# Computing the six attention score vectors on the vector engine from weights already loaded, with the attention columns broadcast through DRAM into idle G space

A Trainium2 kernel in raw Bass, reviewed for correctness before it was run.

## The reference

~~~python
import numpy as np
import jax
import jax.numpy as jnp
def _softmax(x, axis=-1):
    return jax.nn.softmax(x, axis=axis)
def _gelu(x):
    return jax.nn.gelu(x, approximate=True)
def _silu(x):
    return jax.nn.silu(x)
def _sigmoid(x):
    return jax.nn.sigmoid(x)
def _layernorm(x, axis=-1, eps=1e-05):
    m = jnp.mean(x, axis=axis, keepdims=True)
    v = jnp.var(x, axis=axis, keepdims=True)
    return (x - m) / jnp.sqrt(v + eps)
def _scatter_add(tgt, idx, src, axis=0):
    return tgt.at[idx].add(src)
def _segment_sum(src, seg, n):
    return jax.ops.segment_sum(src, seg, n)
kernel_name = 'mk_adj_preln_d4_adj_r2_9d6167'
def setup_inputs(seed: int=0):
    np.random.seed(seed)
    _w = jnp.asarray
    def _rec_inputs():
        import jax
        import jax.numpy as jnp
        _gk = jax.random.key(seed)
        x = -0.000929 + 1 * jax.random.normal(jax.random.fold_in(_gk, 1), (4096, 128), jnp.float32)
        _a = jax.random.bernoulli(jax.random.fold_in(_gk, 2), 0.000488281, (4096, 4096))
        _a = jnp.logical_or(_a, jnp.swapaxes(_a, -1, -2))
        _a = jnp.logical_or(_a, jnp.eye(4096, dtype=bool))
        _af = _a.astype(jnp.float32)
        _af = _af * jax.random.uniform(jax.random.fold_in(_gk, 3), (4096, 4096), jnp.float32, 0.05, 1)
        adj = _af
        return (x, adj)
    x, adj = _rec_inputs()
    def _L0_gnn_setup():
        import jax, jax.numpy as jnp
        import numpy as np
        N = 4096
        H = 128
        key = jax.random.key(seed)
        k_x, k_A, k_W = jax.random.split(key, 3)
        x = jax.random.normal(k_x, (N, H), dtype=jnp.float32)
        A = jax.random.uniform(k_A, (N, N), dtype=jnp.float32)
        alpha = jnp.array([0.5], dtype=jnp.float32)
        bound = 1.0 / np.sqrt(H)
        W = jax.random.uniform(k_W, (H, H), dtype=jnp.float32, minval=-bound, maxval=bound)
        b = jnp.zeros((H,), dtype=jnp.float32)
        t = jnp.zeros((1,), dtype=jnp.float32)
        return {'t': t, 'x': x, 'A': A, 'alpha': alpha, 'W': W, 'b': b}
    _L0_gnn_all = _L0_gnn_setup()
    _L0_gnn_in = {k: v for k, v in _L0_gnn_all.items() if k in ('t', 'alpha', 'W', 'b')}
    del _L0_gnn_all
    def _L1_gnn_setup():
        import jax, jax.numpy as jnp
        import numpy as np
        K = 2
        NEG = -9000000000000000.0
        N, C, CO = (3072, 128, 128)
        def _ln(x, g, b, eps=1e-05):
            m = x.mean(-1, keepdims=True)
            v = ((x - m) ** 2).mean(-1, keepdims=True)
            return (x - m) / jnp.sqrt(v + eps) * g + b
        key = jax.random.key(seed)
        ks = jax.random.split(key, 6)
        x = jax.random.normal(ks[0], (N, C), jnp.float32)
        adj = (jax.random.uniform(ks[1], (N, N)) < 0.01).astype(jnp.float32)
        ff0_w = jax.random.normal(ks[2], (K, C, C), jnp.float32) / np.float32(np.sqrt(C))
        ff1_w = jax.random.normal(ks[3], (K, CO, C), jnp.float32) / np.float32(np.sqrt(C))
        attn_w = jax.random.normal(ks[4], (K, 2 * C), jnp.float32) / np.float32(np.sqrt(2 * C))
        return dict(x=x, adj=adj, ff0_w=ff0_w, ff1_w=ff1_w, attn_w=attn_w, g1=jnp.ones((C,), jnp.float32), b1=jnp.zeros((C,), jnp.float32), g2=jnp.ones((C,), jnp.float32), b2=jnp.zeros((C,), jnp.float32))
    _L1_gnn_all = _L1_gnn_setup()
    _L1_gnn_in = {k: v for k, v in _L1_gnn_all.items() if k in ('ff0_w', 'ff1_w', 'attn_w', 'g1', 'b1', 'g2', 'b2')}
    del _L1_gnn_all
    def _L2_gnn_setup():
        import jax, jax.numpy as jnp
        import numpy as np
        N, D = (4096, 128)
        EDGE_P = 0.004
        NEG = -9000000000000000.0
        LRELU_ALPHA = 0.2
        key = jax.random.key(seed)
        k1, k2, k3, k4, k5 = jax.random.split(key, 5)
        inputs = jax.random.normal(k1, (N, D), jnp.float32)
        adj = (jax.random.uniform(k2, (N, N)) < EDGE_P).astype(jnp.float32)
        idx = jnp.arange(N)
        adj = adj.at[idx, idx].set(1.0)
        cmt_weight = jax.random.normal(k3, (N,), jnp.float32)
        W = jax.random.normal(k4, (D, D), jnp.float32) / np.sqrt(D)
        a = jax.random.normal(k5, (2 * D,), jnp.float32) / np.sqrt(2.0 * D)
        return {'inputs': inputs, 'adj': adj, 'cmt_weight': cmt_weight, 'W': W, 'a': a}
    _L2_gnn_all = _L2_gnn_setup()
    _L2_gnn_in = {k: v for k, v in _L2_gnn_all.items() if k in ('cmt_weight', 'W', 'a')}
    del _L2_gnn_all
    def _L3_gnn_setup():
        import jax, jax.numpy as jnp
        import numpy as np
        N, E, D = (4096, 4096, 128)
        key = jax.random.key(seed)
        k1, k2 = jax.random.split(key)
        X = jax.random.normal(k1, (N, D), dtype=jnp.float32)
        H = jax.random.uniform(k2, (N, E), dtype=jnp.float32)
        return {'X': X, 'H': H}
    _L3_gnn_all = _L3_gnn_setup()
    _L3_gnn_in = {k: v for k, v in _L3_gnn_all.items() if k in ()}
    del _L3_gnn_all
    return {'x': x, 'adj': adj, 'L0_gnn_t': _L0_gnn_in['t'], 'L0_gnn_alpha': _L0_gnn_in['alpha'], 'L0_gnn_W': _L0_gnn_in['W'], 'L0_gnn_b': _L0_gnn_in['b'], 'L1_gnn_ff0_w': _L1_gnn_in['ff0_w'], 'L1_gnn_ff1_w': _L1_gnn_in['ff1_w'], 'L1_gnn_attn_w': _L1_gnn_in['attn_w'], 'L1_gnn_g1': _L1_gnn_in['g1'], 'L1_gnn_b1': _L1_gnn_in['b1'], 'L1_gnn_g2': _L1_gnn_in['g2'], 'L1_gnn_b2': _L1_gnn_in['b2'], 'L2_gnn_cmt_weight': _L2_gnn_in['cmt_weight'], 'L2_gnn_W': _L2_gnn_in['W'], 'L2_gnn_a': _L2_gnn_in['a']}
def reference(x, adj, L0_gnn_t, L0_gnn_alpha, L0_gnn_W, L0_gnn_b, L1_gnn_ff0_w, L1_gnn_ff1_w, L1_gnn_attn_w, L1_gnn_g1, L1_gnn_b1, L1_gnn_g2, L1_gnn_b2, L2_gnn_cmt_weight, L2_gnn_W, L2_gnn_a):
    import jax
    import jax.numpy as jnp
    def _L0_gnn_ref(t, x, A, alpha, W, b):
        import jax, jax.numpy as jnp
        import numpy as np
        N = 4096
        H = 128
        a = alpha[0]
        A_prime = a * A
        diag = jnp.diagonal(A_prime) + (1.0 - a)
        A_prime = A_prime.at[jnp.arange(N), jnp.arange(N)].set(diag)
        out_degree = A_prime.sum(axis=1)
        inv_deg = jnp.where(out_degree == 0.0, 0.0, 1.0 / out_degree)
        x = inv_deg[:, None] * A_prime @ x
        x = x @ W.T + b
        return jax.nn.relu(x)
    def _L1_gnn_ref(x, adj, ff0_w, ff1_w, attn_w, g1, b1, g2, b2):
        import jax, jax.numpy as jnp
        import numpy as np
        K = 2
        NEG = -9000000000000000.0
        N, C, CO = (3072, 128, 128)
        def _ln(x, g, b, eps=1e-05):
            m = x.mean(-1, keepdims=True)
            v = ((x - m) ** 2).mean(-1, keepdims=True)
            return (x - m) / jnp.sqrt(v + eps) * g + b
        n, c = x.shape
        co = ff1_w.shape[1]
        x_norm = _ln(x, g1, b1)
        mask = (adj > 0) | jnp.eye(n, dtype=bool)
        h_next = jnp.zeros((n, co), x.dtype)
        for i in range(K):
            h = x_norm @ ff0_w[i].T
            s_src = h @ attn_w[i, :c]
            s_dst = h @ attn_w[i, c:]
            e = jax.nn.leaky_relu(s_src[:, None] + s_dst[None, :])
            e = jnp.where(mask, e, jnp.float32(NEG))
            atten = jax.nn.softmax(e, axis=1)
            att = atten @ h + x
            att = _ln(att, g2, b2)
            h_next = h_next + jax.nn.elu(att @ ff1_w[i].T) / K
        return h_next
    def _L2_gnn_ref(inputs, adj, cmt_weight, W, a):
        import jax, jax.numpy as jnp
        import numpy as np
        N, D = (4096, 128)
        EDGE_P = 0.004
        NEG = -9000000000000000.0
        LRELU_ALPHA = 0.2
        Wh = inputs @ W
        f_src = Wh @ a[:D]
        f_dst = Wh @ a[D:]
        e = jax.nn.leaky_relu(f_src[:, None] + f_dst[None, :], LRELU_ALPHA)
        e = jnp.where(adj > 0, e, NEG)
        att = jax.nn.softmax(e, axis=-1)
        return jax.nn.relu(att @ Wh)
    def _L3_gnn_ref(X, H):
        import jax, jax.numpy as jnp
        import numpy as np
        N, E, D = (4096, 4096, 128)
        msg = jnp.matmul(H.T, X)
        inv_deg = 1.0 / H.sum(axis=0)
        inv_deg = jnp.where(jnp.isinf(inv_deg), 0.0, inv_deg)
        return msg * inv_deg[:, None]
    h = jnp.maximum(_layernorm(x, axis=-1), 0.0)
    x = x + _L0_gnn_ref(L0_gnn_t, h, adj, L0_gnn_alpha, L0_gnn_W, L0_gnn_b)
    h = jnp.maximum(_layernorm(x, axis=-1), 0.0)
    x = x + _L1_gnn_ref(h, adj, L1_gnn_ff0_w, L1_gnn_ff1_w, L1_gnn_attn_w, L1_gnn_g1, L1_gnn_b1, L1_gnn_g2, L1_gnn_b2)
    h = jnp.maximum(_layernorm(x, axis=-1), 0.0)
    x = x + _L2_gnn_ref(h, adj, L2_gnn_cmt_weight, L2_gnn_W, L2_gnn_a)
    h = jnp.maximum(_layernorm(x, axis=-1), 0.0)
    x = x + _L3_gnn_ref(h, adj)
    return x
_drawn_inputs = setup_inputs
def setup_inputs(seed=0):
    import zlib
    import numpy as np
    out = dict(_drawn_inputs(seed))
    spreads = {'L0_gnn_b': (0.0, 0.1),
     'L1_gnn_g1': (1.0, 0.2),
     'L1_gnn_b1': (0.0, 0.1),
     'L1_gnn_g2': (1.0, 0.2),
     'L1_gnn_b2': (0.0, 0.1)}
    factors = {}
    for name, (base, spread) in spreads.items():
        noise = np.random.default_rng([zlib.crc32(name.encode()), seed]).standard_normal(out[name].shape)
        drawn = base * np.exp(spread * noise) if base else spread * noise
        out[name] = jnp.asarray(drawn.astype(out[name].dtype))
    for name, factor in factors.items():
        out[name] = (out[name] * factor).astype(out[name].dtype)
    return out
~~~

## The kernel before

This version passed the check below.

Parts that the change does not touch are left out, as marked.

~~~python
from contextlib import ExitStack
import concourse.bass as bass
from concourse import mybir
P = 128
ALU = mybir.AluOpType
ACT = mybir.ActivationFunctionType
F32 = mybir.dt.float32
U8 = mybir.dt.uint8
AX_X = mybir.AxisListType.X
EPS = 1e-5
class Steps:
    def __init__(self, eng, sem):
        self.eng, self.sem, self.done, self.extra = eng, sem, 0, None
    def mark(self, ins):
        ins.then_inc(self.sem, 1)
        self.done += 1
    def wait(self):
        self.eng.wait_ge(self.sem, self.done if self.extra is None else self.extra + self.done)
    def then(self, ins):
        self.mark(ins)
        self.wait()
    def enter(self, turn, per_turn):
# ... lines 23 to 26 left out
def graph_layers(nc, x, adj, adj_t, diag, alpha, w0_t, bias0, ff0, ff0_t, ff1_t, attn, g1, b1, g2, b2,
                 w2, w2_t, a2, out, inputs1):
    N, D = x.shape
    T = N // P
    Q = 4
    S = T // Q
    QC = S * P
    DW = D + 1
    PW = D + 4
    HEADS = 2
    BANK = 512
    NB = (S + 2) // 3
    HALF = S // 2
    FIRST = 8
    RING, IDLE, SUMS, MASK = 0, 4, 5, 6
    HOMES = [0, 1, 2, 3, IDLE, MASK + 3, MASK + 4, MASK + 5, MASK + 6, MASK + 7, 0, 1, 2, 3, IDLE, SUMS, MASK + 6, MASK + 7,
             0, 1, 2, 3, IDLE, SUMS, 0, 1, 2, 3, IDLE, SUMS, 0, 1]
    DEEP = 32
    EDGE = (2, 3, 0, 1)
    EB = len(EDGE)
    SPARE = 2
    BLOCKED = (2, 3)
    ASIDE = 2
    WEIGHTS = 14
    WARM = 6
    with ExitStack() as ctx:
        def sb(name, shape, dt=F32):
            return ctx.enter_context(nc.sbuf_tensor(name, shape, dt))
        def sem(name):
            return ctx.enter_context(nc.semaphore(name))
        mask = sb("mask", [P, T * N], U8)
        X = sb("X", [P, T, D])
        G = sb("G", [P, 2, T, DW])
        ring = sb("ring", [P, 5, QC])
        U = sb("U", [P, S * DW])
        V = sb("V", [P, S, D])
        ident = sb("ident", [P, P])
        given_blocks = nc.dram_tensor("given_blocks", (P, T * P), U8, kind="Internal").ap()
        given_rows = nc.dram_tensor("given_rows", (3, N), F32, kind="Internal").ap()
        dot_rows = nc.dram_tensor("dot_rows", (4 * P,), F32, kind="Internal").ap()
        raw_rows = nc.dram_tensor("raw_rows", (2, QC), F32, kind="Internal").ap()
        ff1T = sb("ff1T", [P, HEADS, D])
        score1 = sb("score1", [P, T, 4])
        score2 = sb("score2", [P, T, 2])
        norms = sb("norms", [P, 4, T])
        stats = sb("stats", [P, S, 6])
        mean = sb("mean", [P, S])
        parts = sb("parts", [P, 3, S])
        var = sb("var", [P, S])
        dev = sb("dev", [P, S])
        scale = sb("scale", [P, S])
        shift = sb("shift", [P, S])
        cols = sb("cols", [P, 32])
        rq = sb("rq", [P, S])
        inv = sb("inv", [P, S])
        zero = sb("zero", [P, S])
        centre = ring[:, 0, 0:P]
        E = [ring[:, i, :] for i in range(EB)]
        spare = ring[:, 4, :]
# ... lines 86 to 91 left out
        bias0_b = spare[:, D:2 * D]
        back_w = [spare[:, 2 * D + h * DW:2 * D + (h + 1) * DW] for h in range(HEADS)]
        o = 2 * D + HEADS * DW
        qcol = spare[:, o:o + 4]
        o += 4
        ff0raw = [spare[:, o + h * D:o + (1 + h) * D] for h in range(HEADS)]
        affine = ff0raw[1]
        w2raw = spare[:, o + 2 * D:o + 3 * D]
        dot_w = [w0T] + [spare[:, o + i * D:o + (i + 1) * D] for i in range(3)]
        proj2 = spare[:, o:o + D + 2]
        mean2 = spare[:, o + D + 2:o + 2 * D + 2]
        v_second = spare[:, o + 3 * D + 2 * S:o + 3 * D + 2 * S + T]
        fold, later = [spare[:, o + 3 * D + i * S:o + 3 * D + (i + 1) * S] for i in range(2)]
        stream3 = mask[:, 0:DEEP * QC * 4].bitcast(F32).rearrange("p (s c) -> p s c", c=QC)
        stream0 = mask[:, (Q - 1) * T * QC:].bitcast(F32).rearrange("p (s c) -> p s c", c=QC)
        U3 = U[:, :].rearrange("p (s d) -> p s d", d=DW)
        flat = U[:, 0:S * D]
        g1c, b1c, g2c, b2c, alphac, restc, top, bigc, wbias, vbias = [cols[:, i:i + 1] for i in range(10)]
        twice, apart, squares = [parts[:, i, :] for i in range(3)]
        attnc = cols[:, 10:16]
        qv = cols[:, 16:22]
        hpart = [cols[:, 22 + c:23 + c] for c in range(2)]
        hmean = cols[:, 24:25]
        sfall = hpart[0]
        seen = cols[:, 25:26]
        first_top, fall, vfix, wfix = [cols[:, i:i + 1] for i in range(26, 30)]
        warm = {ACT.Sqrt: cols[:, 30:31], ACT.Exp: cols[:, 31:32]}
        acc = ctx.enter_context(nc.psum_tensor("acc", [P, NB, BANK], F32))
        turn = ctx.enter_context(nc.psum_tensor("turn", [P, 2 * BANK], F32))
        mix = ctx.enter_context(nc.psum_tensor("mix", [P, NB, BANK], F32))
        mixed = mix[:, 0:2, :].rearrange("p b c -> p (b c)")
        mixed3 = mixed.rearrange("p (s d) -> p s d", d=D)
        one = mix[:, 2, 0:P]
        U2 = U[:, 0:QC].rearrange("p (c i) -> p c i", c=2)
        acc2 = acc[:, 0:2, :]
        SLOPE = {1: 0.01, 2: 0.01, 3: 0.2}
        rank = {1: score1[:, :, 0], 2: score1[:, :, 1], 3: score2[:, :, 0]}
        row = {1: score1[:, :, 2], 2: score1[:, :, 3], 3: score2[:, :, 1]}
        EARLY = T - S
        early_top = {1: 1, 3: 4}
        late_top = {1: 2, 2: 3, 3: 5}
        kept_rows = {1: 2, 3: 4}
        def idle(g, part):
            return G[:, g, part * S:(part + 1) * S, :].rearrange("p s d -> p (s d)")[:, 0:QC]
        rows_home = {(1, 0): idle(0, 0), (1, 1): idle(0, 3), (1, 2): idle(0, 2), (1, 3): idle(0, 3),
                     (2, 0): idle(1, 0), (2, 1): idle(1, 1), (2, 2): idle(1, 2), (2, 3): idle(1, 3),
                     (3, 0): idle(0, 0), (3, 1): idle(0, 1), (3, 2): idle(0, 2), (3, 3): idle(0, 3)}
        late_home = {1: idle(0, 1), 3: idle(0, 3)}
        fixes = {1: 1, 3: 2}
        def set_aside(h, p):
            return h == 3 and p < 3 * Q + ASIDE
        def kept_turned(q):
            return idle(1, q)
        x_first, centre_made = sem("x_first"), sem("centre_made")
        xt_kept, x_centred = sem("xt_kept"), sem("x_centred")
        x_loaded = [sem(f"x_loaded{q}") for q in range(Q)]
        w0_loaded, weights_loaded, w2_loaded = sem("w0_loaded"), sem("weights_loaded"), sem("w2_loaded")
        saved, back, stored = sem("saved"), sem("back"), sem("stored")
        last_made, last_summed = sem("last_made"), sem("last_summed")
        deep_loaded = [sem(f"deep_loaded{i}") for i in range(DEEP)]
        first_loaded = [sem(f"first_loaded{i}") for i in range(FIRST)]
        consts_made, dve_step = sem("consts_made"), sem("dve_step")
        own_kept, own_back = sem("own_kept"), sem("own_back")
        affine_made, back_summed, back_placed = sem("affine_made"), sem("back_summed"), sem("back_placed")
        norms_scaled, rows_back = sem("norms_scaled"), sem("rows_back")
        fold_kept = sem("fold_kept")
        qv_summed, qv2_placed = sem("qv_summed"), sem("qv2_placed")
        f_var, f_dev, f_scale, f_norm = sem("f_var"), sem("f_dev"), sem("f_scale"), sem("f_norm")
        f2_var, f2_dev, f2_scale, f2_in = sem("f2_var"), sem("f2_dev"), sem("f2_scale"), sem("f2_in")
        h_turned, h_wide, h_projected, h_placed = sem("h_turned"), sem("h_wide"), sem("h_projected"), sem("h_placed")
        dots_written, dots_loaded = sem("dots_written"), sem("dots_loaded")
        f_turned, f_wide, f_projected, f_placed = sem("f_turned"), sem("f_wide"), sem("f_projected"), sem("f_placed")
        top_placed, top_spread, bias_made, row_shifted = sem("top_placed"), sem("top_spread"), sem("bias_made"), sem("row_shifted")
        rq_shifted, fix_made = sem("rq_shifted"), sem("fix_made")
        v_made, w_made, r_made = sem("v_made"), sem("w_made"), sem("r_made")
        g_scaled = [sem(f"g_scaled{part}") for part in range(Q)]
        half_summed, mean_ready, mean_spread, mean_kept = sem("half_summed"), sem("mean_ready"), sem("mean_spread"), sem("mean_kept")
        fall_made, fold_made, fixed_v, fixed_w = sem("fall_made"), sem("fold_made"), sem("fixed_v"), sem("fixed_w")
        acc_paused = [sem(f"acc_paused{b}") for b in range(NB - 1)]
        acc_scaled = sem("acc_scaled")
        rows_turned, rows_ready, rows_written = sem("rows_turned"), sem("rows_ready"), sem("rows_written")
        rows_loaded = {at: sem(f"rows_loaded{at[0]}{at[1]}") for at in rows_home if at not in ((1, 0), (3, 0))}
        raw_written, raw_loaded, rows_kept = sem("raw_written"), sem("raw_loaded"), sem("rows_kept")
        mask_made, slot_used, e_made, e_used, deep_used = sem("mask_made"), sem("slot_used"), sem("e_made"), sem("e_used"), sem("deep_used")
        acc_summed = [sem(f"acc_summed{b}") for b in range(NB)]
# ... lines 177 to 190 left out
        def edges(h, q):
            first = fixed(q) and q == 0
            if h == 1 and first:
                return [E[2], E[3], idle(0, SPARE), E[0], E[1]]
            if h == 3:
                return [E[0], E[1], idle(0, SPARE), E[2], E[3]] if first else [E[2], E[3], E[0], E[1]]
            return E
        def deep(q, k):
# ... lines 199 to 217 left out
        LAST = (slice(0, S // 2), slice(S // 2, S - 1), slice(S - 1, S))
# ... lines 219 to 246 left out
        def beside(hooks, more):
            assert not hooks.keys() & more.keys()
            return hooks | more
        def quarters(eng, first, last, body, steps=None, per_turn=0):
            with eng.Fori(first, last + 1) as q:
                if steps:
# ... lines 253 to 260 left out
        def _(sp):
# ... lines 262 to 272 left out
            def layer0(q, some=range(T)):
                L = FIRST
# ... lines 275 to 319 left out
            def write_raw(h):
                sp.wait_ge(f_placed, (Q if h == 1 else 2 * Q) + 1)
                sp.dma_start(raw_rows[fixes[h] - 1].rearrange("(s p) -> p s", p=P), row[h][:, 0:S],
                             allow_slow_non_contiguous=True).then_inc(raw_written, 16)
            def load_raw(h, home):
                sp.wait_ge(raw_written, 16 * fixes[h])
                sp.dma_start(home, raw_rows[fixes[h] - 1].partition_broadcast(P)).then_inc(raw_loaded, 16)
            layer0(1)
            layer0(2, range(FIRST))
# ... lines 329 to 335 left out
            load_raw(1, late_home[1])
            sp.wait_ge(f_placed, 2 * Q - 1)
            sp.dma_start(proj2[:, 0:D], w2).then_inc(w2_loaded, 16)
            def write_rows(h):
                sp.wait_ge(rows_ready, h)
# ... lines 341 to 387 left out
            sp.wait_ge(*all_summed(3, 0))
            load_rows(3, 2)
            sp.wait_ge(e_made, (2 * Q + 1) * T)
            load_rows(3, 3)
            layer3(0)
            quarters(sp, 1, Q - 1, layer3)
            for i, some in enumerate(LAST):
                sp.wait_ge(last_made, i + 1)
                sp.dma_start(out.rearrange("(t p) d -> p t d", p=P)[:, (Q - 1) * S:, :][:, some, :], V[:, some, :])\
                    .then_inc(stored, 16)
            sp.wait_ge(stored, 16 * (Q - 1 + len(LAST)))
        @block.gpsimd
        def _(pool):
            nc.gpsimd.memset(ident[:, :], 0.0).then_inc(consts_made, 1)
            pool.wait_ge(consts_made, 1)
            nc.gpsimd.affine_select(out=ident[:, :], in_=ident[:, :], compare_op=ALU.not_equal, fill=1.0,
                                    base=0, pattern=[[-1, P]], channel_multiplier=1).then_inc(consts_made, 1)
            loads = [(bias0_b, bias0.partition_broadcast(P)), (alphac, alpha.partition_broadcast(P)),
                     (w2raw, w2_t), (attnc[:, 0:4], attn), (attnc[:, 4:6], a2),
                     (back_w[0][:, 0:D], ff0_t[0]), (back_w[1][:, 0:D], ff0_t[1])]
            loads += [(ff0raw[h], ff0[h]) for h in range(HEADS)]
            loads += [(c, v.rearrange("(c o) -> c o", o=1)) for c, v in ((g1c, g1), (b1c, b1), (g2c, g2), (b2c, b2))]
            loads += [(ff1T[:, :, :], ff1_t.rearrange("h c o -> c h o"))]
            assert len(loads) == WEIGHTS
            pool.wait_ge(x_loaded[1], 16)
            for dst, src in loads:
                pool.dma_start(dst, src).then_inc(weights_loaded, 16)
            pool.wait_ge(back_placed, 1)
            pool.dma_start(dot_rows.rearrange("(c p) -> p c", p=P), qcol, allow_slow_non_contiguous=True).then_inc(dots_written, 16)
            pool.wait_ge(dots_written, 16)
            pool.dma_start(w0T, dot_rows[0:P].partition_broadcast(P)).then_inc(dots_loaded, 16)
            pool.dma_start(spare[:, o:o + 3 * D], dot_rows[P:4 * P].partition_broadcast(P)).then_inc(dots_loaded, 16)
        @block.tensor
        def _(pe):
            def products(before, k, lhs, g, done, fix, some=range(S), narrow_after=False):
                for s in some:
                    b = s // 3
                    if fix and k == EARLY and s % 3 == 0:
                        pe.wait_ge(acc_scaled, 2 + b + 1)
                    if k == 0 and s % 3 == 0 and before is not None:
                        pe.wait_ge(acc_taken, before + (min(b, 1) if narrow_after else b) + 1)
                    mm = pe.matmul(acc[:, b, (s % 3) * DW:(s % 3) * DW + DW], lhs[:, s * P:(s + 1) * P], g,
                                   start=(k == 0 and s % 3 == 0), stop=(k == T - 1), skip_group_check=True)
                    if k == T - 1 and (s % 3 == 2 or s == S - 1):
                        mm.then_inc(acc_summed[b], 1)
                    elif s == S - 1:
# ... lines 434 to 436 left out
            def wide_products(before, k, moving, g, used, fix):
                for c in range(2):
# ... lines 439 to 442 left out
                    mm = pe.matmul(acc[:, c, :], g, moving[:, c * BANK:(c + 1) * BANK], start=(k == 0), stop=(k == T - 1),
                                   skip_group_check=True)
                    if k == T - 1:
                        mm.then_inc(acc_summed[c], 1)
# ... lines 447 to 456 left out
            def feed(h, p, weights, wide, spreads, posts):
# ... lines 458 to 467 left out
                def project():
                    pe.wait_ge(f_wide, at + 1)
                    wait(pe, f_placed, p if h < 3 else p - Q)
                    wait(pe, post_done, posts)
                    for s in range(S):
# ... lines 473 to 477 left out
            def post1(h, q, spreads, feeds):
# ... lines 479 to 493 left out
                def apply():
                    pe.wait_ge(n_wide, j + 1)
                    pe.wait_ge(f_placed, feeds)
                    for s in range(S):
                        mm = pe.matmul(mixed[:, s * P:(s + 1) * P], U[:, s * P:(s + 1) * P], ff1T[:, h, :],
# ... lines 499 to 501 left out
            def spread_top(i):
                pe.wait_ge(top_placed, i)
                spread(top, one).then_inc(top_spread, 1)
            def run(h, q, hooks):
                n = q + h * Q
                for k in range(T):
                    if h == 0:
                        pe.wait_ge(*loaded0(q, k))
                        if fixed(q) and q == 0 and k < S:
                            if k < HALF - 1:
                                pe.wait_ge(h_placed, k + 1)
                            elif k <= HALF:
                                pe.wait_ge(f_norm if k < HALF else f_placed, 1)
                        elif fixed(q) and q == 0 and k % S == 0:
                            pe.wait_ge(f_placed, k // S + 1)
                        lhs, used = tile0(q, k), slot_used
                    elif h == 4:
# ... lines 519 to 541 left out
            for i in range(WARM):
                pe.matmul(one, nothing, nothing, start=True, stop=True, skip_group_check=True)
            pe.wait_ge(consts_made, 2)
            for half in range(2):
                pe.wait_ge(x_loaded[0] if half else x_first, 16)
                for s in range(half * HALF, (half + 1) * HALF):
                    mm = pe.transpose(turn[:, s * P:(s + 1) * P], X[:, s, :], ident[:, :])
                mm.then_inc(f_turned if half else h_turned, 1)
            pe.wait_ge(centre_made, 1)
            for half in range(2):
                pe.wait_ge(xt_kept, half + 1)
                pe.matmul(turn[:, half * BANK:(half + 1) * BANK], centre, U[:, half * BANK:(half + 1) * BANK],
                          start=True, stop=True, skip_group_check=True).then_inc(x_centred, 1)
            pe.wait_ge(w0_loaded, 16)
            own = [feed(0, p, w0T, D, 0, 0) for p in range(Q)]
            for half in range(2):
                pe.wait_ge(f_wide if half else h_wide, 1)
                for s in range(half * HALF, (half + 1) * HALF):
                    mm = pe.matmul(mixed[:, s * P:(s + 1) * P], V[:, s, :], w0T, start=True, stop=True, skip_group_check=True)
                mm.then_inc(f_projected if half else h_projected, 1)
            def scores_behind_projections():
                pe.wait_ge(weights_loaded, 16 * WEIGHTS)
                pe.wait_ge(f_placed, Q)
                for h, raw in enumerate(ff0raw + [w2raw]):
                    mm = pe.matmul(one[:, 2 * h:2 * h + 2], raw, attnc[:, 2 * h:2 * h + 2], start=True, stop=True,
                                   skip_group_check=True)
                mm.then_inc(qv_summed, 1)
            run(0, 0, {5: own[1][0], 6: own[1][1], 14: own[2][1], 21: own[3][1], 28: scores_behind_projections})
            def turn_weights_back():
                pe.wait_ge(affine_made, 1)
                for h in range(HEADS):
                    pe.matmul(mix[:, h, 0:D], affine, back_w[h][:, 0:D], start=True, stop=True, skip_group_check=True)
                pe.matmul(mix[:, 2, 0:4], affine, qv[:, 0:4], start=True, stop=True, skip_group_check=True)\
                    .then_inc(back_summed, 1)
            run(0, 1, {3: turn_weights_back})
            for q in range(2, Q - 1):
                run(0, q, {})
            run(0, Q - 1, {23: lambda: spread_top(early_top[1])})
            def turn_rows(h):
                pe.wait_ge(r_made, h)
                pe.transpose(mix[0:T, 2, 0:P], row[h], ident[:, :]).then_inc(rows_turned, 1)
            def stage1(q, more={}):
                m = kept_rows[1]
                if fixed(q) and q == 0:
                    own = feed(1, 2 * Q - 1, qcol, 4, 1, Q)
                    ks = [17, 18, 19, 23, 25]
                    run(1, q, at(ks, own + (lambda: spread_top(late_top[1]),
                                            lambda: turn_rows(1), lambda: (pe.wait_ge(rows_ready, 1), spread_top(late_top[2])))))
                else:
                    ks = [1, 23]
                    run(1, q, beside(at(ks, post1(0, q - 1, m, 2 * Q)), more))
            stage1(0)
            stage1(1, {26: lambda: turn_rows(2)})
            pe.wait_ge(rows_ready, 2)
            quarters(pe, 2, Q - 1, stage1)
            def stage2(q):
                m = kept_rows[1]
                if fixed(q) and q == 0:
                    ks = [0, 21]
                    run(2, q, at(ks, post1(0, Q - 1, m, 2 * Q)))
                    return
                steps = post1(1, q - 1, m, 2 * Q + max(0, q - 2))
                waiting = feed(3, q - 2 + 3 * Q, proj2, D + 2, m, q + 2 * Q)[1:] if q > 1 else ()
                if last_of(q):
                    own = feed(3, q - 1 + 3 * Q, proj2, D + 2, m, q + 2 * Q)
                    ks = [1, 11, 12, 19, 25, 26, 28]
                    run(2, q, at(ks, steps + waiting + own + (lambda: spread_top(early_top[3]),)))
                else:
                    ks = [0, 15, 20][:2 + len(waiting)]
                    run(2, q, at(ks, steps + waiting))
            stage2(0)
            pe.wait_ge(qv2_placed, 1)
            for q in range(1, Q):
                stage2(q)
            def spread_mean():
                pe.wait_ge(mean_ready, 1)
                pe.wait_ge(f_placed, 3 * Q)
                pe.matmul(mixed[:, 0:D], hmean.broadcast_to([P, P]), proj2[:, 0:D], start=True, stop=True)\
                    .then_inc(mean_spread, 1)
            steps = post1(1, Q - 1, kept_rows[3] - 1, 3 * Q - 1) + feed(3, 4 * Q - 1, proj2, D + 2, kept_rows[3] - 1, 3 * Q)
# ... lines 622 to 628 left out
            def post3(q):
# ... lines 630 to 634 left out
                def columns():
                    pe.wait_ge(col_summed, q + 1)
                    pe.matmul(mix[:, 2, 0:32], gather, col_part, start=True, stop=True, skip_group_check=True).then_inc(col_gathered, 1)
                return [sums_back, columns] if q == Q - 1 else [columns]
            run(4, 0, {})
# ... lines 640 to 662 left out
        def _(act):
# ... lines 664 to 716 left out
            def feed(h, p, q, between=()):
# ... lines 718 to 762 left out
                if h == 1:
                    act.copy(blocks(score1, q), mix[:, 0, 0:4 * S].rearrange("p (s c) -> p s c", c=4)).then_inc(f_placed, 1)
                    return
                place(h, q)
# ... lines 767 to 770 left out
            def place(h, q):
                for b in range(NB):
# ... lines 773 to 775 left out
                    if h == 3:
                        ins = act.copy(blocks(score2, q, c, 3 * b), got[:, :, D:D + 2])
                ins.then_inc(f_placed, 1)
            def row_exponentials(h, home, m):
                act.wait_ge(rq_shifted, m)
# ... lines 781 to 841 left out
            def wide_take(n):
                wait(act, post_done, n)
                for c in range(2):
                    act.wait_ge(acc_summed[c], n + 1)
                    act.copy(U2[:, c, :], acc2[:, c, :]).then_inc(acc_taken, 1)
            def take(n, later=True):
                wait(act, post_done, n)
                for b in range(NB):
# ... lines 850 to 852 left out
            def post1(h, q, beside=(), fed=False):
# ... lines 854 to 882 left out
                if h == 0:
                    act.wait_ge(elu_made, q + 1)
                    act.activation(V[:, :, :], V[:, :, :], ACT.Copy, bias=-1.0, scale=1.0 / HEADS).then_inc(half_made, 1)
                    act.wait_ge(post_done, j + Q + 1)
                else:
# ... lines 888 to 894 left out
            def post0(q):
                act.wait_ge(f_placed, q + Q)
                settle()
                act.activation(V[:, :, :], blocks(G[:, 0, :, :], q)[:, :, 0:D], ACT.Copy, scale=restc).then_inc(own_made, 1)
# ... lines 899 to 902 left out
            def stage0(q):
                post0(q - 1)
                act.wait_ge(post_done, q)
                feed(1, q - 1 + Q, q - 1)
            act.wait_ge(weights_loaded, 16 * WEIGHTS)
            act.wait_ge(affine_made, 1)
            quarters(act, 1, Q - 1, stage0)
# ... lines 910 to 959 left out
        def _(dve):
# ... lines 961 to 967 left out
            def statistics(src, made):
# ... lines 969 to 971 left out
                def rest():
# ... lines 973 to 980 left out
                    st.then(dve.tensor_scalar(squares, squares, 1.0 / D, EPS, ALU.mult, ALU.add))
                    dve.scalar_tensor_tensor(var[:, :], apart, 0.25, squares, ALU.mult, ALU.add).then_inc(made, 1)
                return [half, rest]
            def scales(got, n, done, keep=None):
# ... lines 985 to 994 left out
            def feed(h, p, q):
# ... lines 996 to 1004 left out
                def dots(c):
# ... lines 1006 to 1012 left out
                    if c == 3:
                        ins.then_inc(f_placed, 1)
                    else:
                        st.mark(ins)
# ... lines 1017 to 1040 left out
            def early_of(h):
                def first():
                    dve.wait_ge(f_placed, (2 * Q if h == 1 else 3 * Q) - 1)
                    dve.reduce_max(top, rank[h][:, 0:EARLY], AX_X).then_inc(top_placed, 1)
                def second():
# ... lines 1046 to 1053 left out
            def biases(h, largest):
                dve.tensor_scalar(vbias, largest, -SLOPE[h], None, ALU.mult)
                dve.tensor_scalar(wbias, largest, -(1.0 - SLOPE[h]), None, ALU.mult).then_inc(bias_made, 1)
            def top_of(h):
                late = h in fixes
                def first():
                    dve.wait_ge(f_placed, 2 * Q if h < 3 else 3 * Q)
                    dve.reduce_max(top, rank[h][:, EARLY if late else 0:T], AX_X).then_inc(top_placed, 1)
                def second():
# ... lines 1063 to 1091 left out
            def scale_sums(h):
                if h == 1:
                    dve.wait_ge(fold_kept, 1)
                    for c in range(2):
                        if c == 0:
                            dve.wait_ge(acc_paused[0], 1)
                        else:
                            dve.wait_ge(e_used, EARLY)
                        dve.tensor_tensor(acc[:, c, :], acc[:, c, :], U2[:, c, :], ALU.mult).then_inc(acc_scaled, 1)
                    return
                dve.wait_ge(fold_made, 1)
                for b in range(NB):
# ... lines 1104 to 1109 left out
                    f = fold[:, 3 * b:3 * b + c].unsqueeze(2).broadcast_to([P, c, DW])
                    dve.tensor_tensor(sums, sums, f, ALU.mult).then_inc(acc_scaled, 1)
            def scale_g(h, part):
                if part == 0:
# ... lines 1114 to 1117 left out
                v = gp[:, :, D:D + 1].broadcast_to([P, S, D])
                dve.tensor_tensor(gp[:, :, 0:D], gp[:, :, 0:D], v, ALU.mult).then_inc(g_scaled[part], 1)
            def run(h, q, hooks):
                m = q + (h - 1) * Q
                early = fixed(q) and q == 0 and h in fixes
                slots = edges(h, q)
                L = len(slots)
# ... lines 1125 to 1136 left out
                for k in range(T):
# ... lines 1138 to 1157 left out
                    dve.scalar_tensor_tensor(slots[k % L], late_home[h] if early and k >= EARLY else rows_home[h, q], rank[h][:, k:k + 1], span(mask, (q * T + k) * QC, QC),
                                             ALU.max, ALU.mult).then_inc(e_made, 1)
                    if k in hooks:
                        hooks[k]()
# ... lines 1162 to 1165 left out
            dve.memset(G[:, 1, :, D - 1], 1.0)
            st.mark(dve.memset(hmean, 0.0))
            own = [feed(0, p, p) for p in range(Q)]
            dve.wait_ge(consts_made, 2)
            dve.tensor_scalar(centre, ident[:, :], 1.0 / D, None, ALU.subtract).then_inc(centre_made, 1)
            dve.wait_ge(x_first, 16)
            own[0][0]()
            dve.wait_ge(x_loaded[0], 16)
            own[0][1]()
            own[0][2]()
            dve.wait_ge(f_scale, 1)
            dve.wait_ge(f_projected, 1)
            dve.tensor_tensor(G[:, 0, HALF:S, 0:D], mixed3[:, HALF:, :], scale[:, HALF:].unsqueeze(2).broadcast_to([P, HALF, D]),
                              ALU.mult).then_inc(f_placed, 1)
            def own_feed(q):
                return [lambda: (dve.wait_ge(x_loaded[q], 16), own[q][0]())] + own[q][1:]
            def masks(q, hooks):
                if fixed(q) and q == Q - 1:
                    dve.wait_ge(acc_summed[NB - 1], Q - 1)
                    dve.wait_ge(mask_made, (Q - 1) * T)
                for k in range(T):
                    if last_of(q) and k % (T // FIRST) == 0 and last_in(MASK + k // (T // FIRST)) is not None:
                        dve.wait_ge(*read0(q, last_in(MASK + k // (T // FIRST))))
                    dve.wait_ge(*loaded0(q, k))
                    dve.tensor_scalar(span(mask, (q * T + k) * QC, QC), tile0(q, k), 0.0, None,
                                      ALU.is_gt).then_inc(mask_made, 1)
                    if k in hooks:
                        hooks[k]()
            def prepare():
                dve.wait_ge(weights_loaded, 16 * WEIGHTS)
                dve.wait_ge(consts_made, 2)
                st.mark(dve.tensor_scalar(restc, alphac, -1.0, 1.0, ALU.mult, ALU.add))
                dve.wait_ge(qv_summed, 1)
                st.mark(dve.tensor_copy(qv, one[:, 0:6]))
                st.then(dve.tensor_scalar(affine, ident[:, :], ident[:, D - 1:D], g1c, ALU.subtract, ALU.mult))
                dve.tensor_copy(affine[:, D - 1:D], b1c).then_inc(affine_made, 1)
            def place_back():
                dve.wait_ge(back_summed, 1)
                for h in range(HEADS):
                    dve.tensor_copy(back_w[h][:, 0:D], mix[:, h, 0:D])
                    dve.tensor_copy(back_w[h][:, D:DW], ident[:, D - 1:D])
                for c, i in enumerate((1, 3, 0, 2)):
                    ins = dve.tensor_copy(qcol[:, c:c + 1], mix[:, 2, i:i + 1])
                ins.then_inc(back_placed, 1)
            def dots_there():
                dve.wait_ge(dots_loaded, 32)
            def small_turn(p):
                dve.wait_ge(f_norm, p + 1)
                dve.wait_ge(f_wide, p)
                dve.transpose(turn[:, :], flat_v).then_inc(f_turned, 1)
            masks(0, at([0, 1, 2, 6, 7, 8, 11, 16, 17, 18, 21], own_feed(1) + own_feed(2) + [lambda: small_turn(2)]
                        + own_feed(3) + [lambda: small_turn(3)]))
            prepare()
            dve.wait_ge(consts_made, 2)
            def post0(q):
                def divisors():
                    dve.wait_ge(acc_taken, taken(0, q + 1))
                    st.then(dve.tensor_scalar(inv[:, :], Ud, alphac, restc, ALU.mult, ALU.add))
                    st.then(dve.tensor_scalar(zero[:, :], inv[:, :], 0.0, None, ALU.is_equal))
                    st.then(dve.tensor_tensor(inv[:, :], inv[:, :], zero[:, :], ALU.add))
                    st.mark(dve.reciprocal(inv[:, :], inv[:, :]))
                    st.then(dve.tensor_scalar(zero[:, :], zero[:, :], -1.0, 1.0, ALU.mult, ALU.add))
                    st.mark(dve.tensor_tensor(inv[:, :], inv[:, :], zero[:, :], ALU.mult))
                def own_part():
                    st.wait()
                    dve.wait_ge(own_made, q + 1)
                    dve.scalar_tensor_tensor(Uf, Uf, alphac, V3, ALU.mult, ALU.add).then_inc(inv_ready, 1)
                def bias():
                    dve.wait_ge(divided, q + 1)
# ... lines 1235 to 1239 left out
                def self_loops():
                    dve.wait_ge(own_kept, 16 * (q + 1))
                    for s in range(S):
                        ins = dve.tensor_tensor(diagonal(q, s), diagonal(q, s), ident[:, :], ALU.max)
                    st.mark(ins)
                return [divisors, own_part, bias, add, self_loops]
            def stage0(q, more={}):
# ... lines 1247 to 1253 left out
            def post1(h, q):
                j = q + h * Q
                n = j + Q
                def residual():
# ... lines 1258 to 1266 left out
                    some(0)
                def some(first):
                    for s in range(first, first + HALF):
                        ins = dve.scalar_tensor_tensor(U3[:, s, 0:D], mix[:, s // 3, (s % 3) * DW:(s % 3) * DW + D], inv[:, s:s + 1],
# ... lines 1271 to 1329 left out
            dve.tensor_copy(proj2[:, D:D + 1], qv[:, 5:6])
            dve.tensor_copy(proj2[:, D + 1:D + 2], qv[:, 4:5]).then_inc(qv2_placed, 1)
            def stage2(q):
                steps = post1(1, q - 1) + feed(3, q - 1 + 3 * Q, q - 1)
                waiting = {13: feed(3, q - 2 + 3 * Q, q - 2)[-1]} if q > 1 else {}
                if last_of(q):
                    ks = [4, 4, 6, 8, 9, 16, 16, 18, 20, 23, 28, 30, 30]
                    run(2, q, beside(at(ks, steps + early_of(3)), waiting))
                else:
                    ks = [4, 5, 6, 7, 8, 11, 19, 19, 20, 22, 23, 26]
                    run(2, q, beside(at(ks, steps[:-1]), waiting))
            for q in range(1, Q):
                stage2(q)
            scale_g(3, 0)
            def mean_of_all():
                dve.wait_ge(half_summed, Q)
                dve.tensor_scalar(hmean, hmean, 1.0 / N, None, ALU.mult).then_inc(mean_ready, 1)
            def keep_mean():
                dve.wait_ge(mean_spread, 1)
# ... lines 1349 to 1431 left out
def kernel(**inputs):
# ... lines 1433 to 1447 left out
    for name, a in given.items():
        a = np.ascontiguousarray(a)
        arrays[f"in_{name}"] = a
        args.append(nc.dram_tensor(f"in_{name}", a.shape, mybir.dt.from_np(a.dtype), kind="ExternalInput").ap())
    args.append(nc.dram_tensor("out_x", g["x"].shape, F32, kind="ExternalOutput").ap())
    args.append(nc.dram_tensor("inputs1", (P, g["x"].size // P), F32, kind="Internal").ap())
# ... lines 1454 to 1457 left out
~~~

## The change

The six vectors `qv` (attention weights pulled back through `ff0` and `W`) used to need second layouts of the weights, two small column loads and three PE matmuls inside the first adjacency pass. Now `attn` and `a2` are laid out as rows in `attn_rows`, broadcast to all partitions in a part of `G` that is idle at that time, and multiplied on the vector engine with `ff0_t` and `w2`, with the row sums taken by `accum_out`. This drops four of the fourteen weight loads and the PE hook at step 28, and `turn_weights_back` takes over the wait for `f_placed`.

~~~diff
--- before.py
+++ after.py
@@ -46,9 +46,9 @@
     EB = len(EDGE)
     SPARE = 2
     BLOCKED = (2, 3)
     ASIDE = 2
-    WEIGHTS = 14
+    WEIGHTS = 10
     WARM = 6
     with ExitStack() as ctx:
         def sb(name, shape, dt=F32):
             return ctx.enter_context(nc.sbuf_tensor(name, shape, dt))
@@ -63,8 +63,9 @@
         ident = sb("ident", [P, P])
         given_blocks = nc.dram_tensor("given_blocks", (P, T * P), U8, kind="Internal").ap()
         given_rows = nc.dram_tensor("given_rows", (3, N), F32, kind="Internal").ap()
         dot_rows = nc.dram_tensor("dot_rows", (4 * P,), F32, kind="Internal").ap()
+        attn_rows = nc.dram_tensor("attn_rows", (6 * P,), F32, kind="Internal").ap()
         raw_rows = nc.dram_tensor("raw_rows", (2, QC), F32, kind="Internal").ap()
         ff1T = sb("ff1T", [P, HEADS, D])
         score1 = sb("score1", [P, T, 4])
         score2 = sb("score2", [P, T, 2])
@@ -107,9 +108,8 @@
         U3 = U[:, :].rearrange("p (s d) -> p s d", d=DW)
         flat = U[:, 0:S * D]
         g1c, b1c, g2c, b2c, alphac, restc, top, bigc, wbias, vbias = [cols[:, i:i + 1] for i in range(10)]
         twice, apart, squares = [parts[:, i, :] for i in range(3)]
-        attnc = cols[:, 10:16]
         qv = cols[:, 16:22]
         hpart = [cols[:, 22 + c:23 + c] for c in range(2)]
         hmean = cols[:, 24:25]
         sfall = hpart[0]
@@ -137,8 +137,9 @@
                      (2, 0): idle(1, 0), (2, 1): idle(1, 1), (2, 2): idle(1, 2), (2, 3): idle(1, 3),
                      (3, 0): idle(0, 0), (3, 1): idle(0, 1), (3, 2): idle(0, 2), (3, 3): idle(0, 3)}
         late_home = {1: idle(0, 1), 3: idle(0, 3)}
         fixes = {1: 1, 3: 2}
+        attn_b, attn_product = idle(1, 1)[:, 0:6 * P], idle(1, 2)[:, 0:D]
         def set_aside(h, p):
             return h == 3 and p < 3 * Q + ASIDE
         def kept_turned(q):
             return idle(1, q)
@@ -154,9 +155,9 @@
         own_kept, own_back = sem("own_kept"), sem("own_back")
         affine_made, back_summed, back_placed = sem("affine_made"), sem("back_summed"), sem("back_placed")
         norms_scaled, rows_back = sem("norms_scaled"), sem("rows_back")
         fold_kept = sem("fold_kept")
-        qv_summed, qv2_placed = sem("qv_summed"), sem("qv2_placed")
+        attn_kept, attn_spread, qv2_placed = sem("attn_kept"), sem("attn_spread"), sem("qv2_placed")
         f_var, f_dev, f_scale, f_norm = sem("f_var"), sem("f_dev"), sem("f_scale"), sem("f_norm")
         f2_var, f2_dev, f2_scale, f2_in = sem("f2_var"), sem("f2_dev"), sem("f2_scale"), sem("f2_in")
         h_turned, h_wide, h_projected, h_placed = sem("h_turned"), sem("h_wide"), sem("h_projected"), sem("h_placed")
         dots_written, dots_loaded = sem("dots_written"), sem("dots_loaded")
@@ -402,17 +403,22 @@
             pool.wait_ge(consts_made, 1)
             nc.gpsimd.affine_select(out=ident[:, :], in_=ident[:, :], compare_op=ALU.not_equal, fill=1.0,
                                     base=0, pattern=[[-1, P]], channel_multiplier=1).then_inc(consts_made, 1)
             loads = [(bias0_b, bias0.partition_broadcast(P)), (alphac, alpha.partition_broadcast(P)),
-                     (w2raw, w2_t), (attnc[:, 0:4], attn), (attnc[:, 4:6], a2),
+                     (w2raw, w2),
                      (back_w[0][:, 0:D], ff0_t[0]), (back_w[1][:, 0:D], ff0_t[1])]
-            loads += [(ff0raw[h], ff0[h]) for h in range(HEADS)]
             loads += [(c, v.rearrange("(c o) -> c o", o=1)) for c, v in ((g1c, g1), (b1c, b1), (g2c, g2), (b2c, b2))]
             loads += [(ff1T[:, :, :], ff1_t.rearrange("h c o -> c h o"))]
             assert len(loads) == WEIGHTS
             pool.wait_ge(x_loaded[1], 16)
             for dst, src in loads:
                 pool.dma_start(dst, src).then_inc(weights_loaded, 16)
+            for first, cols_of in ((0, attn), (4, a2)):
+                n = cols_of.shape[1]
+                pool.dma_start(attn_rows[first * P:(first + n) * P].rearrange("(c p) -> p c", p=P), cols_of,
+                               allow_slow_non_contiguous=True).then_inc(attn_kept, 16)
+            pool.wait_ge(attn_kept, 32)
+            pool.dma_start(attn_b, attn_rows.partition_broadcast(P)).then_inc(attn_spread, 16)
             pool.wait_ge(back_placed, 1)
             pool.dma_start(dot_rows.rearrange("(c p) -> p c", p=P), qcol, allow_slow_non_contiguous=True).then_inc(dots_written, 16)
             pool.wait_ge(dots_written, 16)
             pool.dma_start(w0T, dot_rows[0:P].partition_broadcast(P)).then_inc(dots_loaded, 16)
@@ -558,18 +564,12 @@
                 pe.wait_ge(f_wide if half else h_wide, 1)
                 for s in range(half * HALF, (half + 1) * HALF):
                     mm = pe.matmul(mixed[:, s * P:(s + 1) * P], V[:, s, :], w0T, start=True, stop=True, skip_group_check=True)
                 mm.then_inc(f_projected if half else h_projected, 1)
-            def scores_behind_projections():
-                pe.wait_ge(weights_loaded, 16 * WEIGHTS)
-                pe.wait_ge(f_placed, Q)
-                for h, raw in enumerate(ff0raw + [w2raw]):
-                    mm = pe.matmul(one[:, 2 * h:2 * h + 2], raw, attnc[:, 2 * h:2 * h + 2], start=True, stop=True,
-                                   skip_group_check=True)
-                mm.then_inc(qv_summed, 1)
-            run(0, 0, {5: own[1][0], 6: own[1][1], 14: own[2][1], 21: own[3][1], 28: scores_behind_projections})
+            run(0, 0, {5: own[1][0], 6: own[1][1], 14: own[2][1], 21: own[3][1]})
             def turn_weights_back():
                 pe.wait_ge(affine_made, 1)
+                pe.wait_ge(f_placed, Q)
                 for h in range(HEADS):
                     pe.matmul(mix[:, h, 0:D], affine, back_w[h][:, 0:D], start=True, stop=True, skip_group_check=True)
                 pe.matmul(mix[:, 2, 0:4], affine, qv[:, 0:4], start=True, stop=True, skip_group_check=True)\
                     .then_inc(back_summed, 1)
@@ -1194,10 +1194,14 @@
             def prepare():
                 dve.wait_ge(weights_loaded, 16 * WEIGHTS)
                 dve.wait_ge(consts_made, 2)
                 st.mark(dve.tensor_scalar(restc, alphac, -1.0, 1.0, ALU.mult, ALU.add))
-                dve.wait_ge(qv_summed, 1)
-                st.mark(dve.tensor_copy(qv, one[:, 0:6]))
+                dve.wait_ge(attn_spread, 16)
+                for i in range(6):
+                    own_weights = back_w[i // 2][:, 0:D] if i < 4 else w2raw
+                    ins = dve.scalar_tensor_tensor(attn_product, own_weights, 1.0, attn_b[:, i * P:(i + 1) * P],
+                                                   ALU.mult, ALU.mult, accum_out=qv[:, i:i + 1])
+                st.mark(ins)
                 st.then(dve.tensor_scalar(affine, ident[:, :], ident[:, D - 1:D], g1c, ALU.subtract, ALU.mult))
                 dve.tensor_copy(affine[:, D - 1:D], b1c).then_inc(affine_made, 1)
             def place_back():
                 dve.wait_ge(back_summed, 1)
~~~

## The check

The check is the build for the chip, then a run in the instruction-level simulator with its race detector on. The run must end, and the outputs must be finite and agree with the reference within bounds. The ways it can end:

A. it passes
B. a data race: two accesses to the same memory (SBUF, PSUM or DRAM) that nothing orders, a PSUM bank conflict among them
C. a semaphore race: a wait that different increments can meet, or an increment or clear that is not ordered with a wait and can change what the wait sees
D. deadlock or hang: instructions wait on each other for ever, whether the build finds the cycle, the simulator stops, or the run times out
E. NaN or inf turns up in an output or on the way
F. wrong values: finite, but they differ from the reference by more than the check allows
G. a read of memory that was never written or still holds another tile's data, or an access out of bounds
H. the build refuses the kernel: no space, an operand or instruction that the hardware rules do not allow, or a check of the builder such as low-precision accumulation
I. the chip stops the program with an error

## The review, before the run

**New scratch in G (least trusted).** `attn_b` is `idle(1, 1)[:, 0:6 * P]` and `attn_product` is `idle(1, 2)[:, 0:D]`. `idle(1, 1)` flattens `G[:, 1, 8:16, :]` with row length DW = 129, so the first 768 columns are blocks 8 to 12 complete and 123 columns of block 13.

This space is not untouched. The vector engine opens with `dve.memset(G[:, 1, :, D - 1], 1.0)`, which writes column 127 of all 32 blocks. In flattened part 1 these are columns 127, 256, 385, 514, 643, 772 and on. The first five lie inside `attn_b`. In part 2, column 127 is the last column of `attn_product`.

*What orders the memset before the DMA?* The memset carries no semaphore. The next vector instruction marks `dve_step`, which the visible Pool code never waits for. Before issuing `pool.dma_start(attn_b, ...)`, Pool waits on these:
- `consts_made`, which Pool increments itself.
- `x_loaded[1]`, a load of x. SP's issue code is not shown, but an input load has no evident need of the vector engine.
- `attn_kept`, Pool's own DRAM-to-DRAM copies.

None of these follows from the vector engine in the code shown. `attn_spread` orders only the DMA before the products. So the memset and the broadcast write the same bytes unordered. The distance in time is large, but a detector that follows semaphores does not count time.

*Values.* Even with that order fixed, the ones look lost. `affine` uses column D-1 as the bias row, and `back_w[h][:, D:DW]` takes `ident[:, D-1:D]`, so column D-1 of G must be 1 to give the attention denominators. If the layer 1 feed fills only columns 0 to D-2, blocks 8 to 12 keep attention weights there and block 16 keeps a product. Six of 32 blocks would then be wrong. The feed body is not shown and might rewrite the column.

**Algebra.** The old form was `ff0[h].T @ attn`, indexed by input channel. The new form sums `ff0_t[h][in, out] * attn[out]` along the free axis, which is the same vector. For layer 2, `w2raw` now holds `w2`, so the sum is W a. `i // 2` gives heads 0, 0, 1, 1 and then `w2raw`, matching the old column pairs. Safe.

**DRAM layout.** `rearrange("(c p) -> p c")` places column c at `attn_rows[c*P:(c+1)*P]`. Offsets 0 and 4 with widths 4 and 2 fill 768 entries exactly. `pool.wait_ge(attn_kept, 32)` covers both writes before the broadcast read. Safe.

**Counts.** The loads are 5 + 4 + 1 = 10, equal to `WEIGHTS`. Waits use `16 * WEIGHTS`. `attn_spread` gets 16 once and is waited for at 16. No visible use of `qv_summed` or `attnc` remains.

**Vector chain.** The six products share `attn_product` on one in-order engine. The last is marked, and the `st.then` on `affine` waits for it. PE reads `qv` only after `affine_made`, so `qv` is ready. `accum_out` on `scalar_tensor_tensor` is a small legality and semantics risk.

**Spare region.** `affine` is no longer loaded by DMA, so nothing is in flight there. `w2raw` is overwritten by the `dot_rows` broadcast only after `back_placed`, which follows the products. Safe.

**PSUM.** `turn_weights_back` writes mix banks 0 to 2. The new `pe.wait_ge(f_placed, Q)` keeps it behind the readers of the layer 0 projections. Safe.

**Deadlock.** Pool issues the broadcast before it waits for `back_placed`, and the vector engine reaches `prepare` without needing anything later from Pool. No cycle.

**Later users of the scratch.** ACT waits for `affine_made` before its layer 1 feeds, so the reads of `attn_b` are finished by then. Only the earlier writer is left unordered.

Chances: A 0.09, B 0.62, C 0.01, D 0.01, E 0.01, F 0.22, G 0.01, H 0.03, I 0.00.
Forecast: B.

## The result

The version failed with a data race.

~~~text
RaceCondition: Single-core race (core 0)
WRITE(G) without proper synchronization with prior op WRITE(G) which is DVE instruction #2, but this WRITE is only synchronized with DVE instructions through #0. The current op is SDMA packets on SWDGE queue 0 (qPoolDynamic) engines 0,1,2,3,4,5,6,7,8,9,10,11,12,13,14,15 (#12 on engine 0).
Prior Instruction I-6147 : DVE Memset out=[dt.float32@G_set+4256:[[8256, 128], [129, 32]]] mode=Const constant=1065353216 
Current Instruction I-890 :  PL DMACopy wait:S[attn_kept]>=32 out=[dt.float32@G_set+5160:[[8256, 128], [1, 768]]] in=[dt.float32@attn_rows_set:[[0, 128], [1, 768]]] queue=qPoolDynamic mode=Copy oob_is_err=True cce_op=AluOpType.bypass single_packet=False ant_dge_precooked=False  update:S[attn_spread]+=16
~~~

## The repair

A later version passed the same check. Against the failing version:

~~~diff
--- before.py
+++ after.py
@@ -132,19 +132,19 @@
         late_top = {1: 2, 2: 3, 3: 5}
         kept_rows = {1: 2, 3: 4}
         def idle(g, part):
             return G[:, g, part * S:(part + 1) * S, :].rearrange("p s d -> p (s d)")[:, 0:QC]
         rows_home = {(1, 0): idle(0, 0), (1, 1): idle(0, 3), (1, 2): idle(0, 2), (1, 3): idle(0, 3),
                      (2, 0): idle(1, 0), (2, 1): idle(1, 1), (2, 2): idle(1, 2), (2, 3): idle(1, 3),
                      (3, 0): idle(0, 0), (3, 1): idle(0, 1), (3, 2): idle(0, 2), (3, 3): idle(0, 3)}
         late_home = {1: idle(0, 1), 3: idle(0, 3)}
         fixes = {1: 1, 3: 2}
-        attn_b, attn_product = idle(1, 1)[:, 0:6 * P], idle(1, 2)[:, 0:D]
+        attn_b, attn_product = ring[:, 1, 0:6 * P], ring[:, 2, 0:6 * D]
         def set_aside(h, p):
             return h == 3 and p < 3 * Q + ASIDE
         def kept_turned(q):
             return idle(1, q)
         x_first, centre_made = sem("x_first"), sem("centre_made")
         xt_kept, x_centred = sem("xt_kept"), sem("x_centred")
         x_loaded = [sem(f"x_loaded{q}") for q in range(Q)]
         w0_loaded, weights_loaded, w2_loaded = sem("w0_loaded"), sem("weights_loaded"), sem("w2_loaded")
         saved, back, stored = sem("saved"), sem("back"), sem("stored")
@@ -1192,19 +1192,19 @@
                     if k in hooks:
                         hooks[k]()
             def prepare():
                 dve.wait_ge(weights_loaded, 16 * WEIGHTS)
                 dve.wait_ge(consts_made, 2)
                 st.mark(dve.tensor_scalar(restc, alphac, -1.0, 1.0, ALU.mult, ALU.add))
                 dve.wait_ge(attn_spread, 16)
                 for i in range(6):
                     own_weights = back_w[i // 2][:, 0:D] if i < 4 else w2raw
-                    ins = dve.scalar_tensor_tensor(attn_product, own_weights, 1.0, attn_b[:, i * P:(i + 1) * P],
+                    ins = dve.scalar_tensor_tensor(attn_product[:, i * D:(i + 1) * D], own_weights, 1.0, attn_b[:, i * P:(i + 1) * P],
                                                    ALU.mult, ALU.mult, accum_out=qv[:, i:i + 1])
                 st.mark(ins)
                 st.then(dve.tensor_scalar(affine, ident[:, :], ident[:, D - 1:D], g1c, ALU.subtract, ALU.mult))
                 dve.tensor_copy(affine[:, D - 1:D], b1c).then_inc(affine_made, 1)
             def place_back():
                 dve.wait_ge(back_summed, 1)
                 for h in range(HEADS):
                     dve.tensor_copy(back_w[h][:, 0:D], mix[:, h, 0:D])
                     dve.tensor_copy(back_w[h][:, D:DW], ident[:, D - 1:D])
~~~

## Which parts matter

Each of these was run through the same check:

- only the part of the repair at lines 141 to 141 (from `attn_b, attn_product = idle(1, 1)[:, 0:6 * P], idle(1, 2)[:, 0:D]`) of the failing version: was refused by the build ("AssertionError: scalar_tensor_tensor free size mismatch: AP[0] has 768 elements per partition, AP[1] has 128 elements per partition /   line 1458, in kernel: graph_layers(nc, *args) /   line 959, in graph_layers: @block.vector")
- only the part of the repair at lines 1201 to 1201 (from `ins = dve.scalar_tensor_tensor(attn_product, own_weights, 1.0, attn_b[`) of the failing version: was refused by the build ("IndexError: slice (Some(128), Some(256), None) for dimension 1 is out of range [0, 128] for [128, 128] /   line 1458, in kernel: graph_layers(nc, *args) /   line 959, in graph_layers: @block.vector")

## Why

**The fault.** The change puts the attention broadcast into space in `G` that an earlier vector instruction also writes, and nothing orders the two writes:

- `attn_b, attn_product = idle(1, 1)[:, 0:6 * P], idle(1, 2)[:, 0:D]`
- `pool.dma_start(attn_b, attn_rows.partition_broadcast(P)).then_inc(attn_spread, 16)`

**The addresses.** `G` is `[P, 2, T, DW]` with T = 32 and DW = 129. A partition therefore holds 2·32·129 = 8256 elements, and set 1 starts at element 4128. `idle(1, 1)` starts at block 8, which is 4128 + 8·129 = 5160. The message gives the DMA as `G_set+5160` with 768 contiguous elements.

The prior write is `G_set+4256:[[8256, 128], [129, 32]]` with constant 1065353216, which is 1.0f. Since 4256 = 4128 + 128, it fills column 128, that is column D, of all 32 blocks of set 1. In blocks 8 to 12 this is 5160 plus 128, 257, 386, 515 and 644. The next would be 773, beyond 768. So five elements per partition are written by both.

The printed line `dve.memset(G[:, 1, :, D - 1], 1.0)` starts at 4255, not 4256. It is a neighbour of the named memset, which no printed line contains. The printed memset overlaps `attn_b` in five elements too, and `attn_product` in one.

**The order.** Before the broadcast, the visible Pool code waits for `consts_made` (its own), `x_loaded[1]` and `attn_kept` (raised by its own two copies). The tool finds the DMA synchronised only through vector instruction #0, while the memset is #2. `attn_spread` orders the vector products after the DMA. It does nothing for a vector write before it.

**The repair.** Line 141 moves `attn_b` to `ring[:, 1, 0:6 * P]` and `attn_product` to `ring[:, 2, 0:6 * D]`. The broadcast no longer touches `G`, so the overlap with both memsets is gone. That cures this race rather than hiding it, and the whole repair passed, so the ring slots are ordered well enough for the detector.

Line 1201 gives each of the six products its own 128 columns. It does not change where the broadcast lands, so it has no part in the reported race.

Each part alone was refused by the build. With only line 141, a 768-wide output meets 128-wide inputs. With only line 1201, the slice 128:256 leaves a 128-wide tensor. These refusals show that the lines depend on each other in shape. They do not show that the wider product buffer was needed.

Moving both names to the ring with `attn_product` kept 128 wide and line 1201 unchanged would still leave six unfenced vector writes to one buffer; not run. A wait in Pool on the memsets would order the writes but still let attention weights replace the ones; not run.

**Not settled.** The evidence does not show:

- whether six unfenced vector writes to one buffer would have been a second race;
- whether the memset at column 127 would have been reported too;
- whether anything rewrites columns 127 and 128 of set 1 before they are read, and so whether the values would have been wrong.

## On a chip

The Trainium skill's architecture overview says engines run in parallel and synchronise only through semaphores, so the order is not guaranteed on a chip either. By the code, the early memset would very probably be finished long before a broadcast that follows several waits and DMAs. The likelier harm is that attention weights steadily replace ones in five blocks, which does damage only if they are read before anything rewrites them, and that is not shown.

## The review in hindsight

The forecast of B was right, and so was the pair of accesses in kind: an early vector memset of ones in set 1 of `G` against the `attn_b` DMA. The deciding step was to unfold `idle(1, 1)` into blocks and columns and then list every semaphore Pool waits for, finding none that follows from the vector engine.

The review named the memset at column 127, where the tool named one at column 128. That second memset is in lines left out above, so missing it is no fault of the reading.

Two statements went further than the code allowed. "Only the earlier writer is left unordered" assumed the printed memset was the only early writer. The claim that column D-1 must be 1 "to give the attention denominators" rests on a feed that is not printed, and no run tested it; the count of six damaged blocks was given only under a stated condition on that feed.

"The six products share `attn_product` on one in-order engine" was also passed without a wait to quote. The repair separated those writes, but no run shows that this was needed.

## What to carry to other kernels

When scratch is moved into space called idle, list every earlier writer and reader of those bytes, including one-time setup such as a strided memset of a single column, and find the semaphore that orders the new writer after it. Flatten the strided view and compute element offsets, since a contiguous slice across rows also covers their constant columns. A semaphore raised by the new DMA orders the readers that wait for it, not the writers before it. Ask as well whether the constants that the scratch covers are needed later, because an added wait would not bring them back.
